# Cross-attention scores: hi/lo split of queries and keys repacked into one key plane with half-height correction matmuls, with the semaphores to match

A Trainium2 kernel in raw Bass, reviewed for correctness before it was run.

## The reference

~~~python
import numpy as np
import jax
import jax.numpy as jnp
def _softmax(x, axis=-1):
    return jax.nn.softmax(x, axis=axis)
def _gelu(x):
    return jax.nn.gelu(x, approximate=True)
def _silu(x):
    return jax.nn.silu(x)
def _sigmoid(x):
    return jax.nn.sigmoid(x)
def _layernorm(x, axis=-1, eps=1e-05):
    m = jnp.mean(x, axis=axis, keepdims=True)
    v = jnp.var(x, axis=axis, keepdims=True)
    return (x - m) / jnp.sqrt(v + eps)
def _scatter_add(tgt, idx, src, axis=0):
    return tgt.at[idx].add(src)
def _segment_sum(src, seg, n):
    return jax.ops.segment_sum(src, seg, n)
kernel_name = 'mk_decoder_preln_d1_seqx_r4_f9e012'
def setup_inputs(seed: int=0):
    np.random.seed(seed)
    _w = jnp.asarray
    def _rec_inputs():
        import jax
        import jax.numpy as jnp
        _rk = jax.random.key(seed)
        x = -0.0002928 + 1 * jax.random.normal(jax.random.fold_in(_rk, 1), (1, 2048, 256), jnp.float32)
        _lenS = 2048 - jax.random.randint(jax.random.fold_in(_rk, 7), (1,), 0, max(1, 2048 // 4) + 1, jnp.int32)
        _lenS2 = 1601 - jax.random.randint(jax.random.fold_in(_rk, 8), (1,), 0, max(1, 1601 // 4) + 1, jnp.int32)
        _ctx_1024P = jax.random.normal(jax.random.fold_in(_rk, 11), (1, 16, 256), jnp.float32)
        _ctx_1024c = jax.random.dirichlet(jax.random.fold_in(_rk, 511), 0.3 * jnp.ones((16,), jnp.float32), (1, 1601))
        _ctx_1024t = jnp.einsum('bsk,bkd->bsd', _ctx_1024c, _ctx_1024P)
        _ctx_1024t = _ctx_1024t * jax.lax.rsqrt(jnp.mean(jnp.square(_ctx_1024t)) + 1e-12) * 0.953939
        ctx_1024 = -1.39393e-06 + 0.999914 * (_ctx_1024t + 0.3 * jax.random.normal(jax.random.fold_in(_rk, 611), (1, 1601, 256), jnp.float32))
        _validS = jnp.arange(2048)[None, :] < _lenS[:, None]
        _validS2 = jnp.arange(1601)[None, :] < _lenS2[:, None]
        _causal = jnp.tril(jnp.ones((2048, 2048), dtype=bool))
        mask_BxSxS2_bf1 = jnp.ones((1, 2048, 1601), dtype=bool)
        return (x, ctx_1024, mask_BxSxS2_bf1)
    x, ctx_1024, mask_BxSxS2_bf1 = _rec_inputs()
    def _L0_attn_setup():
        import jax, jax.numpy as jnp
        import numpy as np
        HIDDEN = 256
        B, S = (8, 512)
        key = jax.random.key(seed)
        k1, k2, k3, k4 = jax.random.split(key, 4)
        gain = 1.2
        bound = gain * np.sqrt(6.0 / (HIDDEN + HIDDEN))
        return {'hidden_states': jax.random.normal(k1, (B, S, HIDDEN), dtype=jnp.float32), 'Wq': jax.random.uniform(k2, (HIDDEN, HIDDEN), jnp.float32, -bound, bound), 'bq': jnp.zeros((HIDDEN,), jnp.float32), 'Wv': jax.random.uniform(k3, (HIDDEN, HIDDEN), jnp.float32, -bound, bound), 'bv': jnp.zeros((HIDDEN,), jnp.float32), 'anomaly_matrix': jax.random.uniform(k4, (HIDDEN, HIDDEN), jnp.float32, -2.0, 2.0)}
    _L0_attn_all = _L0_attn_setup()
    _L0_attn_in = {k: v for k, v in _L0_attn_all.items() if k in ('Wq', 'bq', 'Wv', 'bv', 'anomaly_matrix')}
    del _L0_attn_all
    def _L0_xattn_setup():
        import jax, jax.numpy as jnp
        import numpy as np
        DIM = 256
        HEAD_DIM = 64
        NUM_HEADS = DIM // HEAD_DIM
        SCALE = HEAD_DIM ** (-0.5)
        key = jax.random.key(seed)
        k_x, k_ctx, k_wq, k_wkv, k_wo = jax.random.split(key, 5)
        B, N, M = (2, 512, 512)
        x = jax.random.normal(k_x, (B, N, DIM), dtype=jnp.float32)
        context = jax.random.normal(k_ctx, (B, M, DIM), dtype=jnp.float32)
        mask = jnp.ones((B, N, M), dtype=bool)
        s = DIM ** (-0.5)
        Wq = jax.random.normal(k_wq, (DIM, DIM), dtype=jnp.float32) * s
        Wkv = jax.random.normal(k_wkv, (DIM, 2 * DIM), dtype=jnp.float32) * s
        Wo = jax.random.normal(k_wo, (DIM, DIM), dtype=jnp.float32) * s
        return {'x': x, 'context': context, 'mask': mask, 'Wq': Wq, 'Wkv': Wkv, 'Wo': Wo}
    _L0_xattn_all = _L0_xattn_setup()
    _L0_xattn_in = {k: v for k, v in _L0_xattn_all.items() if k in ('Wq', 'Wkv', 'Wo')}
    del _L0_xattn_all
    def _L0_ffn_setup():
        import jax, jax.numpy as jnp
        import numpy as np
        D_MODEL = 256
        D_FF = 1024
        N_EXPERTS = 4
        key = jax.random.key(seed)
        ks = jax.random.split(key, 8)
        s_in = 1.0 / np.sqrt(D_MODEL)
        s_ff = 1.0 / np.sqrt(D_FF)
        x = jax.random.normal(ks[0], (4, 512, D_MODEL), dtype=jnp.float32)
        W1 = jax.random.uniform(ks[1], (N_EXPERTS, D_MODEL, D_FF), jnp.float32, -s_in, s_in)
        b1 = jax.random.uniform(ks[2], (N_EXPERTS, D_FF), jnp.float32, -s_in, s_in)
        W2 = jax.random.uniform(ks[3], (N_EXPERTS, D_FF, D_MODEL), jnp.float32, -s_ff, s_ff)
        b2 = jax.random.uniform(ks[4], (N_EXPERTS, D_MODEL), jnp.float32, -s_ff, s_ff)
        Wg = jax.random.uniform(ks[5], (D_MODEL, N_EXPERTS), jnp.float32, -s_in, s_in)
        bg = jax.random.uniform(ks[6], (N_EXPERTS,), jnp.float32, -s_in, s_in)
        return {'x': x, 'W1': W1, 'b1': b1, 'W2': W2, 'b2': b2, 'Wg': Wg, 'bg': bg}
    _L0_ffn_all = _L0_ffn_setup()
    _L0_ffn_in = {k: v for k, v in _L0_ffn_all.items() if k in ('W1', 'b1', 'W2', 'b2', 'Wg', 'bg')}
    del _L0_ffn_all
    return {'x': x, 'ctx_1024': ctx_1024, 'mask_BxSxS2_bf1': mask_BxSxS2_bf1, 'L0_attn_Wq': _L0_attn_in['Wq'], 'L0_attn_bq': _L0_attn_in['bq'], 'L0_attn_Wv': _L0_attn_in['Wv'], 'L0_attn_bv': _L0_attn_in['bv'], 'L0_attn_anomaly_matrix': _L0_attn_in['anomaly_matrix'], 'L0_xattn_Wq': _L0_xattn_in['Wq'], 'L0_xattn_Wkv': _L0_xattn_in['Wkv'], 'L0_xattn_Wo': _L0_xattn_in['Wo'], 'L0_ffn_W1': _L0_ffn_in['W1'], 'L0_ffn_b1': _L0_ffn_in['b1'], 'L0_ffn_W2': _L0_ffn_in['W2'], 'L0_ffn_b2': _L0_ffn_in['b2'], 'L0_ffn_Wg': _L0_ffn_in['Wg'], 'L0_ffn_bg': _L0_ffn_in['bg']}
def reference(x, ctx_1024, mask_BxSxS2_bf1, L0_attn_Wq, L0_attn_bq, L0_attn_Wv, L0_attn_bv, L0_attn_anomaly_matrix, L0_xattn_Wq, L0_xattn_Wkv, L0_xattn_Wo, L0_ffn_W1, L0_ffn_b1, L0_ffn_W2, L0_ffn_b2, L0_ffn_Wg, L0_ffn_bg):
    import jax
    import jax.numpy as jnp
    def _L0_attn_ref(hidden_states, Wq, bq, Wv, bv, anomaly_matrix):
        import jax, jax.numpy as jnp
        import numpy as np
        HIDDEN = 256
        B, S = (8, 512)
        input_norm = jnp.linalg.norm(hidden_states, axis=-1, keepdims=True)
        scaled = hidden_states / (input_norm + 1e-09)
        q = jnp.einsum('bsh,oh->bso', scaled, Wq) + bq
        v = jnp.einsum('bsh,oh->bso', scaled, Wv) + bv
        tq = jnp.einsum('bsh,hk->bsk', q, anomaly_matrix)
        scores = jnp.einsum('bsh,bth->bst', q, tq) / jnp.sqrt(jnp.float32(HIDDEN))
        probs = jax.nn.softmax(scores, axis=-1)
        ctx = jnp.einsum('bst,bth->bsh', probs, v)
        return ctx * input_norm
    def _L0_xattn_ref(x, context, mask, Wq, Wkv, Wo):
        import jax, jax.numpy as jnp
        import numpy as np
        DIM = 256
        HEAD_DIM = 64
        NUM_HEADS = DIM // HEAD_DIM
        SCALE = HEAD_DIM ** (-0.5)
        B, N, C = x.shape
        M = context.shape[1]
        H, D = (NUM_HEADS, HEAD_DIM)
        q = (x @ Wq).reshape(B, N, H, D).transpose(0, 2, 1, 3)
        kv = (context @ Wkv).reshape(B, M, 2, H, D).transpose(2, 0, 3, 1, 4)
        k, v = (kv[0], kv[1])
        attn = jnp.einsum('bhnd,bhmd->bhnm', q, k) * SCALE
        attn = jnp.where(mask[:, None, :, :], attn, -jnp.inf)
        attn = jax.nn.softmax(attn, axis=-1)
        out = jnp.einsum('bhnm,bhmd->bhnd', attn, v)
        out = out.transpose(0, 2, 1, 3).reshape(B, N, C)
        return out @ Wo
    def _L0_ffn_ref(x, W1, b1, W2, b2, Wg, bg):
        import jax, jax.numpy as jnp
        import numpy as np
        D_MODEL = 256
        D_FF = 1024
        N_EXPERTS = 4
        gate_logits = jnp.einsum('bld,de->ble', x, Wg) + bg
        idx = jnp.argmax(jax.nn.softmax(gate_logits, axis=-1), axis=-1)
        h = jnp.einsum('bld,edf->belf', x, W1) + b1[None, :, None, :]
        h = jax.nn.gelu(h, approximate=False)
        y = jnp.einsum('belf,efd->beld', h, W2) + b2[None, :, None, :]
        onehot = jax.nn.one_hot(idx, N_EXPERTS, dtype=x.dtype)
        out = jnp.einsum('beld,ble->bld', y, onehot)
        return out
    x = x + _L0_attn_ref(_layernorm(x, axis=-1), L0_attn_Wq, L0_attn_bq, L0_attn_Wv, L0_attn_bv, L0_attn_anomaly_matrix)
    x = x + _L0_xattn_ref(_layernorm(x, axis=-1), ctx_1024, mask_BxSxS2_bf1, L0_xattn_Wq, L0_xattn_Wkv, L0_xattn_Wo)
    x = x + _L0_ffn_ref(_layernorm(x, axis=-1), L0_ffn_W1, L0_ffn_b1, L0_ffn_W2, L0_ffn_b2, L0_ffn_Wg, L0_ffn_bg)
    return x
_drawn_inputs = setup_inputs
def setup_inputs(seed=0):
    import zlib
    import numpy as np
    out = dict(_drawn_inputs(seed))
    spreads = {'L0_attn_bq': (0.0, 0.727), 'L0_attn_bv': (0.0, 0.1)}
    factors = {'L0_attn_Wq': 5.042,
     'L0_attn_Wv': 2.858,
     'L0_attn_anomaly_matrix': 4.824,
     'L0_ffn_b1': 8.0,
     'L0_ffn_b2': 6.19,
     'L0_ffn_bg': 3.29}
    for name, (base, spread) in spreads.items():
        noise = np.random.default_rng([zlib.crc32(name.encode()), seed]).standard_normal(out[name].shape)
        drawn = base * np.exp(spread * noise) if base else spread * noise
        out[name] = jnp.asarray(drawn.astype(out[name].dtype))
    for name, factor in factors.items():
        out[name] = (out[name] * factor).astype(out[name].dtype)
    return out
~~~

## The kernel before

This version passed the check below.

Parts that the change does not touch are left out, as marked.

~~~python
from contextlib import ExitStack
import numpy as np
import concourse.bass as bass
from concourse import mybir
ALU = mybir.AluOpType
ACT = mybir.ActivationFunctionType
AX = mybir.AxisListType
F32 = mybir.dt.float32
F32R = mybir.dt.float32r
F16 = mybir.dt.float16
BF16 = mybir.dt.bfloat16
U8 = mybir.dt.uint8
I32 = mybir.dt.int32
U32 = mybir.dt.uint32
P = 128
N = 2048
D = 256
C = D // P
T = N // P
M = 1601
H = 4
HD = D // H
KB = 402
MP = 4 * KB
MC = -(-M // P)
MLAST = M - (MC - 1) * P
NB = N // 512
E = 4
DF = 1024
FC = DF // P
EPS = 1e-5
PAD_BIAS = -3.38e38
MAX_CAP = 3.0e38
MASKED = 3.4e38
REGION = N + P
SPARE = E * REGION
REC = D + 4
BLOCKS = T + E - 1
XROWS = SPARE + E * P
V_TOP = 4096.0
XHALF = 2 * 512
RING = 4
NOBODY = 65536.0
NG = -(-MC // 4)
XG = [range(4 * g, min(4 * g + 4, MC)) for g in range(NG)]
BANKS = {("x", 2, 2): 0, ("x", 2, 3): 1, ("xn",): 2, ("x", 3, 0): 0, ("xq",): 2, ("qs",): 2,
# ... lines 47 to 59 left out
def emit(nc, io, ctx):
    def sb(name, shape, dt, on=None):
        return (on or ctx).enter_context(nc.sbuf_tensor(name, shape, dt))
    def sem(name):
        return ctx.enter_context(nc.semaphore(name))
    u_dram = nc.dram_tensor("u_dram", [T, P, 2 * C, P], F32, kind="Internal").ap()
    rows_dram = nc.dram_tensor("rows_dram", [XROWS, REC], F32, kind="Internal").ap()
    scores = ctx.enter_context(nc.psum_tensor("scores", [P, 4, 512], F32))
    flip = ctx.enter_context(nc.psum_tensor("flip", [P, 3, 512], F32))
    self_out = flip[:, 2, :]
    cross_out = ctx.enter_context(nc.psum_tensor("cross_out", [P, 512], F32))
# ... lines 71 to 129 left out
    v_tmp = sb("v_tmp", [P, 2, D], F32, pro)
    stats_pro = sb("stats_pro", [P, T, 6], F32, pro)
    mv_pro = sb("mv_pro", [P, T, 2], F32, pro)
    var_eps = sb("var_eps", [P, T], F32, pro)
    rstd_pro = sb("rstd_pro", [P, T], F32, pro)
    std_pro = sb("std_pro", [P, T], F32, pro)
    norm_eps = sb("norm_eps", [P, T], F32, pro)
    norm_inv = sb("norm_inv", [P, T], F32, pro)
    row_scale = sb("row_scale", [P, T], F32, pro)
    bq_col = sb("bq_col", [P, C], F32, pro)
    bv_row = sb("bv_row", [P, D], F32, pro)
    pro.close()
    keys_cross = sb("keys_cross", [P, 2, H, MP], F32R, keep)
    vals_cross = sb("vals_cross", [P, MC, H, 2, HD], F16, keep)
    pro2 = ExitStack()
    w2_raw = sb("w2_raw", [P, 4, C, D], F32, pro2)
    wk_dup = sb("wk_dup", [P, 2, C, H, 2, HD], F32R, pro2)
    wv_cross = sb("wv_cross", [P, 2, C, D], F32R, pro2)
    ctx_raw = sb("ctx_raw", [P, C, KB], F32, pro2)
    ctx_t = sb("ctx_t", [P, 2, C, MP], F32R, pro2)
    v_f32 = sb("v_f32", [P, MC, D], F32, pro2)
    v_max = sb("v_max", [P, 2, 4], F32, pro2)
    v_top = sb("v_top", [P, 2], F32, pro2)
    pro2.close()
    loop = ExitStack()
    u_tile = sb("u_tile", [P, 2 * C, P], F32R, loop)
    x_tile = sb("x_tile", [P, D], F32, loop)
    exp_self = sb("exp_self", [P, N], F32, loop)
    ps_self = sb("ps_self", [P, 4, 2, 512], F32R, loop)
    mask_tile = sb("mask_tile", [P, M], U8, loop)
    mask_bias = sb("mask_bias", [P, MP], BF16, loop)
    exp_cross = sb("exp_cross", [P, 2, MP], F32, loop)
    ps_cross = sb("ps_cross", [P, 4, 2, 512], F16, loop)
    x1 = sb("x1", [P, D], F32, loop)
    x1_old = sb("x1_old", [P, D], F32, loop)
    xn = sb("xn", [P, D], F32, loop)
    xt = sb("xt", [P, 2, C, P], F32R, loop)
    qs = sb("qs", [P, H, 2, HD], F32R, loop)
    qt = sb("qt", [P, H, P], F32R, loop)
    o_tile = sb("o_tile", [P, H, HD], F32, loop)
    ot = sb("ot", [P, 2, C, P], F32R, loop)
    xn3 = sb("xn3", [P, D], F32, loop)
    x3t = sb("x3t", [P, C, P], F32, loop)
    bs1 = sb("bs1", [P, 6], F32, loop)
    mv1 = sb("mv1", [P, 2], F32, loop)
    rs1 = sb("rs1", [P, 2], F32, loop)
    bs3 = sb("bs3", [P, 6], F32, loop)
    mv3 = sb("mv3", [P, 2], F32, loop)
    rs3 = sb("rs3", [P, 2], F32, loop)
    norm_col = sb("norm_col", [P, 1], F32, loop)
    smax = sb("smax", [P, NB], F32, loop)
# ... lines 181 to 247 left out
    self_p_lo = sem("self_p_lo")
    self_p_used = sem("self_p_used")
    norm_ready = sem("norm_ready")
    coef_step = sem("coef_step")
    x1_ready = sem("x1_ready")
    stats1 = sem("stats1")
    rstd1 = sem("rstd1")
    xn_ready = sem("xn_ready")
    xn_flipped = sem("xn_flipped")
    xt_hi = sem("xt_hi")
    xt_lo = sem("xt_lo")
    q_ready = sem("q_ready")
    qs_hi = sem("qs_hi")
    qs_lo = sem("qs_lo")
    q_flipped = sem("q_flipped")
    qt_ready = sem("qt_ready")
    bias_ready = sem("bias_ready")
    cross_scores_ready = sem("cross_scores_ready")
    cross_max_half = sem("cross_max_half")
    cross_max_ready = sem("cross_max_ready")
    cross_exp_ready = sem("cross_exp_ready")
    cross_flipped = sem("cross_flipped")
    cross_p_hi = sem("cross_p_hi")
    cross_p_lo = sem("cross_p_lo")
    cross_p_used = sem("cross_p_used")
    o_summed = sem("o_summed")
    o_step = sem("o_step")
    o_ready = sem("o_ready")
# ... lines 276 to 333 left out
    f_stored = sem("f_stored")
    def bank(use):
        return BANKS[use]
    GROUPS = N // 512
# ... lines 338 to 340 left out
    CONSTANTS = 15
    MIDDLE = 5
# ... lines 343 to 358 left out
    def _(sp):
# ... lines 360 to 363 left out
        for g in range(1, 4):
            sp.dma_start(x_all[:, 4 * g:4 * g + 4, :], x_rows[:, 4 * g:4 * g + 4, :]).then_inc(x_rows_loaded[g], 16)
        sp.dma_start(bq_col[:, :], io["bq"].rearrange("(c p) -> p c", p=P), allow_slow_non_contiguous=True).then_inc(biases_loaded, 16)
        sp.dma_start(bv_row[:, :], bass.AP(io["bv"].tensor, 0, [[0, P], [1, D]])).then_inc(biases_loaded, 16)
        sp.dma_start(bg_row[:, :], bass.AP(io["bg"].tensor, 0, [[0, P], [1, E]])).then_inc(biases_loaded, 16)
# ... lines 369 to 444 left out
    def _(pool):
# ... lines 446 to 536 left out
        def blocks(b, k):
# ... lines 538 to 549 left out
            if k >= 1:
# ... lines 551 to 554 left out
                pool.indirect_dma_start(out=io["out"][:, :],
                                        out_offset=bass.IndirectOffsetOnAxis(ap=who[:, (k - 1) % RING, 0:1], axis=0),
                                        in_=out_f[:, (k - 1) % 2, :], in_offset=None, bounds_check=last_row,
                                        oob_is_err=False).wait_op(constants_set, CONSTANTS, "sem-ge").then_inc(f_stored, 16)
        run_blocks(pool, blocks)
    @block.tensor
    def _(pe):
        def three(out, lhs, rhs, first=True, last=True):
            n = 0
            for c in range(C):
# ... lines 565 to 579 left out
        def flip_x_pro(g):
            for c in range(C):
# ... lines 582 to 584 left out
                for n in range(4):
                    tr = pe.transpose(flip[:, c, n * P:(n + 1) * P], x_all[:, 4 * g + n, c * P:(c + 1) * P], ident[:, :])
                tr.then_inc(pro_flipped, 1)
        flip_x_pro(0)
        for g in range(GROUPS):
# ... lines 590 to 607 left out
        for m in range(MC):
            rows = P if m < MC - 1 else MLAST
            if m == 0:
                pe.wait_ge(cross_w_lo, 2)
            pe.wait_ge(ctx_lo, (m * P + rows - 1) // KB + 1)
            if m >= 2:
                pe.wait_ge(cross_v_copied, m - 1)
            three(flip[0:rows, m % 2, 0:D], lambda a, c: ctx_t[:, a, c, m * P:m * P + rows],
                  lambda b, c: wv_cross[:, b, c, :]).then_inc(cross_v_ready, 1)
        for g in range(4):
            for h in range(H):
                if g:
                    pe.wait_ge(cross_k_lo, H * (g - 1) + h + 1)
                elif h < 2:
                    pe.wait_ge(pro_q_lo, C * GROUPS)
                else:
                    pe.wait_ge(pro_v_biased, 4 * GROUPS)
                three(scores[:, h, 0:KB], lambda a, c: wk_dup[:, a, c, h, :, :],
                      lambda b, c: ctx_t[:, b, c, g * KB:(g + 1) * KB]).then_inc(cross_k_ready, 1)
        pe.wait_ge(cross_k_lo, 4 * H)
        def self_scores(j, k, n):
            if n == 0:
                pe.wait_ge(u_loaded, 16 * (j + 1))
            if k >= 2:
                pe.wait_ge(cross_max_half if n < 2 else cross_max_ready, 4 * (j - 1))
            elif k == 1:
                pe.wait_ge(self_exp, 1 + n // 2)
            three(scores[:, n, :], lambda a, c: u_tile[:, a * C + c, :],
                  lambda b, c: keys_self[:, b, c, n * 512:(n + 1) * 512]).then_inc(scores_ready, 1)
        def self_flip(j, k, g):
# ... lines 638 to 640 left out
            for n in range(4):
                m = 4 * g + n
                tr = pe.transpose(flip[:, bank(use), n * P:(n + 1) * P], exp_self[:, m * P:(m + 1) * P], ident[:, :])
            tr.then_inc(self_flipped, 1)
        def self_values(j, k, g):
            pe.wait_ge(self_p_lo, 4 * j + g + 1)
            for n in range(4):
                m = 4 * g + n
                for a, b in ((0, 0), (0, 1), (1, 0)):
                    mm = pe.matmul(self_out[:, 0:D], ps_self[:, g, a, n * P:(n + 1) * P], vals_self[:, m, b, :],
                                   start=(m == 0 and a == 0 and b == 0), stop=(m == T - 1 and a == 1))
            mm.then_inc(self_p_used, 1)
        def cross_scores(j, k, h, half):
            if h == 0 and half == 0:
                pe.wait_ge(qt_ready, j)
            if h == 0 and k < T:
                pe.wait_ge(self_exp, 2 * j + half + 1)
            if h > 0 or k >= T:
                pe.wait_ge(cross_max_ready if half else cross_max_half, 4 * (j - 1) + h)
            for n in (2 * half, 2 * half + 1):
                for part in range(2):
                    mm = pe.matmul(scores[:, n, 0:KB], qt[:, h, :], keys_cross[:, part, h, n * KB:(n + 1) * KB],
                                   start=(part == 0), stop=(part == 1))
            mm.then_inc(cross_scores_ready, 1)
        def cross_flip(j, k, h, g):
            use = ("x", h, g)
            t = j - stage_of(use)
            if g % 2 == 0:
                pe.wait_ge(cross_exp_ready, 8 * t + 2 * h + g // 2 + 1)
            for n, m in enumerate(XG[g]):
                rows = P if m < MC - 1 else MLAST
                tr = pe.transpose(flip[0:rows, bank(use), n * P:(n + 1) * P], exp_cross[:, h % 2, m * P:m * P + rows], ident[:, :])
            tr.then_inc(cross_flipped, 1)
        def cross_values(j, k, h, g):
            t = j - (2 if (h, g) in ((2, 0), (2, 1)) else stage_of(("x", h, g)))
            pe.wait_ge(cross_p_lo, 16 * t + 4 * h + g + 1)
            if h == 0 and g == 0 and k >= 2:
                pe.wait_ge(o_summed, t)
            for n, m in enumerate(XG[g]):
# ... lines 680 to 682 left out
                mm = pe.matmul(cross_out[:, h * P:h * P + HD], ps_cross[0:rows, g, 1, n * P:(n + 1) * P],
                               vals_cross[0:rows, m, h, 0, :], start=False, stop=(m == MC - 1), skip_group_check=True)
            mm.then_inc(cross_p_used, 1)
        def small(use, j, k, ready, value, filled, work):
            pe.wait_ge(ready, value)
            work(flip[:, bank(use), :]).then_inc(filled, 1)
        def flip_row(src):
            def work(out):
                for c in range(C):
                    tr = pe.transpose(out[:, c * P:(c + 1) * P], src[:, c * P:(c + 1) * P], ident[:, :])
                return tr
            return work
        def flip_queries(out):
            for h in range(H):
                tr = pe.transpose(out[:, h * P:(h + 1) * P], qs[:, h, :, :].bitcast(F32), ident[:, :])
            return tr
        def gate(out):
            for c in range(C):
                mm = pe.matmul(out[:, 0:E], x3t[:, c, :], wg[:, c, :], start=(c == 0), stop=(c == C - 1))
            return mm
        def rank(out):
            pe.matmul(out[:, 0:E], below[:, :], onehot16[:, :], start=True, stop=True)
            return pe.matmul(out[:, E:2 * E], ones[:, :], onehot16[:, :], start=True, stop=True)
        def body(j, k):
            a, b, c = k < T, 1 <= k <= T, k >= 2
            if a:
                self_scores(j, k, 0)
# ... lines 710 to 728 left out
            if c:
                pe.wait_ge(cross_p_lo, 16 * j - 21)
                cross_flip(j, k, 3, 0)
            if b:
                pe.wait_ge(xt_lo, j)
                small(("xq",), j, k, xt_lo, j, q_ready,
                      lambda out: three(out[:, 0:D], lambda a, c: xt[:, a, c, :], lambda b, c: wq_cross[:, b, c, :]))
            if a:
                self_scores(j, k, 3)
            if c:
                cross_values(j, k, 2, 0)
            if b:
                pe.wait_ge(qs_lo, j)
                small(("qs",), j, k, qs_lo, j, q_flipped, flip_queries)
            if c:
                cross_values(j, k, 2, 1)
                cross_values(j, k, 2, 2)
                cross_values(j, k, 2, 3)
                pe.wait_ge(cross_p_lo, 16 * j - 20)
                cross_flip(j, k, 3, 1)
                if k == T + 1:
                    pe.wait_ge(cross_p_lo, 16 * j - 22)
                else:
                    pe.wait_ge(qt_ready, j)
                cross_flip(j, k, 3, 2)
                cross_values(j, k, 3, 0)
            if b:
                cross_scores(j, k, 0, 0)
            if a:
                if k == 1:
                    pe.wait_ge(self_p_lo, 4 * j)
                elif k > 0:
                    pe.wait_ge(cross_p_lo, 16 * j - 19)
                self_flip(j, k, 0)
            if c:
                cross_values(j, k, 3, 1)
                pe.wait_ge(cross_p_lo, 16 * j - 18)
                cross_flip(j, k, 3, 3)
            if a:
                if k == 1:
                    pe.wait_ge(qt_ready, j)
                elif k > 0:
                    pe.wait_ge(cross_p_lo, 16 * j - 17)
                self_flip(j, k, 1)
            if b:
                cross_scores(j, k, 0, 1)
            if c:
                cross_values(j, k, 3, 2)
            if a:
                pe.wait_ge(self_p_lo, 4 * j + 1)
                self_flip(j, k, 2)
            if b:
                cross_scores(j, k, 1, 0)
# ... lines 782 to 866 left out
        def flip_x(b, k):
            pe.wait_ge(f_xn, b + 1)
            for c in range(C):
                tr = pe.transpose(self_out[:, c * P:(c + 1) * P], xn_f[:, c * P:(c + 1) * P], ident[:, :])
            tr.then_inc(f_x_flipped, 1)
        def blocks(b, k):
            if k == 0:
                flip_x(0, 0)
            if k >= 1:
                for n in range(2):
                    pe.wait_ge(f_gelu, 2 * (b - 1) + n + 1)
                    for c in range(4):
                        f = 4 * n + c
                        tr = pe.transpose(flip[:, n, c * P:(c + 1) * P], hidden[:, f * P:(f + 1) * P], ident[:, :])
                    tr.then_inc(f_h_flipped, 1)
            if k < BLOCKS:
                if k == 0:
# ... lines 884 to 891 left out
            if k >= 1:
# ... lines 893 to 897 left out
                for f in range(FC):
                    if f % 4 == 0:
                        pe.wait_ge(f_ht_lo, 2 * (b - 1) + f // 4 + 1)
                    for a, p in ((0, 0), (0, 1), (1, 0)):
                        mm = pe.matmul(cross_out[:, 0:D], ht[:, a, f, :], w2s[:, p, f, bass.ds(off2, D)],
                                       start=(f == 0 and a == 0 and p == 0), stop=(f == FC - 1 and a == 1))
                mm.then_inc(f_y, 1)
        run_blocks(pe, blocks)
    @block.scalar
    def _(act):
        def copy(out, in_, **kw):
            return act.activation(out, in_, ACT.Copy, **kw)
        act.wait_ge(self_w_loaded, 16 * 3)
        for n in range(3):
            copy(w_self[:, n, 0, :, :], w_raw[:, n, :, :]).then_inc(self_w_hi, 1)
        def u_hi(g):
            for o in range(C):
# ... lines 915 to 918 left out
                act.activation(u_out[:, :, o, :], out[:, :].rearrange("p (t s) -> p t s", t=4), ACT.Copy,
                               scale=1.0 / 16.0).then_inc(u_hi_ready, 1)
        def xt_hi_pro(g):
            for c in range(C):
                act.wait_ge(pro_flipped, C * g + c + 1)
                if g >= 2:
                    act.wait_ge(pro_v_ready, 4 * (g - 1))
                    act.wait_ge(pro_q_ready, C * (g - 1))
                copy(xt_pro[:, g % 2, 0, c, :], flip[:, c, :]).then_inc(pro_xt_hi, 1)
        xt_hi_pro(0)
        act.wait_ge(biases_loaded, 64)
        for g in range(GROUPS):
# ... lines 931 to 936 left out
            for n in range(4):
                act.wait_ge(pro_v_biased, 4 * g + n + 1)
                copy(vals_self[:, 4 * g + n, 0, :], v_tmp[:, n % 2, :]).then_inc(pro_v_hi, 1)
            u_hi(g)
            if g == 0:
                act.wait_ge(cross_w_loaded, 64)
                for dup in range(2):
                    copy(wk_dup[:, 0, :, :, dup, :], w2_raw[:, 0, :, :].rearrange("p c (h d) -> p c h d", h=H)).then_inc(cross_w_hi, 1)
                for n, w in ((1, wv_cross), (2, wq_cross), (3, wo_cross)):
                    copy(w[:, 0, :, :], w2_raw[:, n, :, :]).then_inc(cross_w_hi, 1)
            act.wait_ge(ctx_loaded, 16 * (g + 1))
            act.wait_ge(v_scale_step, 1)
            copy(ctx_t[:, 0, :, g * KB:min((g + 1) * KB, M)], ctx_raw[:, :, 0:min(KB, M - g * KB)]).then_inc(ctx_hi, 1)
        for m in range(MC):
            rows = P if m < MC - 1 else MLAST
            act.wait_ge(cross_v_ready, m + 1)
            act.wait_ge(v_pool_step, 1)
            copy(v_f32[0:rows, m, :], flip[0:rows, m % 2, 0:D]).then_inc(cross_v_copied, 1)
        act.wait_ge(u_stored, 16 * GROUPS)
        act.wait_ge(u_lo_ready, C * GROUPS)
        act.wait_ge(pro_v_lo, 4 * GROUPS)
        for g in range(4):
            for h in range(H):
                act.wait_ge(cross_k_ready, H * g + h + 1)
                copy(keys_cross[:, 0, h, g * KB:(g + 1) * KB], scores[:, h, 0:KB]).then_inc(cross_k_hi, 1)
                if g >= 2:
                    for m in value_chunks(H * (g - 2) + h):
                        act.wait_ge(v_scale_step, 4)
                        act.activation(vals_cross[:, m, :, 0, :], v_f32[:, m, :].rearrange("p (h d) -> p h d", h=H), ACT.Copy,
                                       scale=v_scale[:, 0:1]).then_inc(cross_v_hi, 1)
        copy(barrier[:, 0:1], ident[:, 0:1]).then_inc(prologue_done, 1)
        act.wait_ge(prologue_done, 3)
        def weights_hi(n):
            e = n % E
            act.wait_ge(w_loaded[n % 2], 16 * (n // 2 + 1))
            if n < E:
                copy(w1s[:, 0, :, e * DF:(e + 1) * DF], w_stage[:, n % 2, :].rearrange("p (c n) -> p c n", c=C)).then_inc(w_hi, 1)
            else:
                act.wait_ge(cross_p_used, 16 * T)
                copy(w2s[:, 0, :, e * D:(e + 1) * D], w_stage[:, n % 2, :].rearrange("p (c n) -> p c n", c=FC)).then_inc(w_hi, 1)
        def cross_hi(j, k, h, g):
            use = ("x", h, g)
# ... lines 979 to 984 left out
            if not (k == 1 and h == 0):
                act.wait_ge(cross_p_used, 16 * t + 4 * h + g - 3)
            copy(ps_cross[0:rows, g, 0, 0:w], flip[0:rows, bank(use), 0:w]).then_inc(cross_p_hi, 1)
        def self_hi(j, k, g):
            act.wait_ge(self_flipped, 4 * j + g + 1)
            if k >= 1:
                act.wait_ge(self_p_used, 4 * j + g - 3)
            copy(ps_self[:, g, 0, :], flip[:, bank(("s", g)), :]).then_inc(self_p_hi, 1)
        def body(j, k):
            a, b, c = k < T, 1 <= k <= T, k >= 2
            if k == T + 1:
                act.activation(barrier[:, 1:2], ident[:, 0:1], ACT.Gelu).then_inc(gelu_table, 1)
            if c:
                cross_hi(j, k, 2, 2)
            if b:
                act.wait_ge(xn_flipped, j)
                copy(xt[:, 0, :, :], flip[:, bank(("xn",)), 0:D].rearrange("p (c s) -> p c s", c=C)).then_inc(xt_hi, 1)
            if c:
                cross_hi(j, k, 2, 3)
            if k == T:
                weights_hi(0)
            if b:
                act.wait_ge(q_ready, j)
                if k >= 2:
                    act.wait_ge(q_flipped, j - 1)
                copy(qs[:, :, 0, :], flip[:, bank(("xq",)), 0:D].rearrange("p (h d) -> p h d", h=H)).then_inc(qs_hi, 1)
            if c:
                cross_hi(j, k, 3, 0)
            if b:
                act.wait_ge(q_flipped, j)
                if k >= 2:
                    act.wait_ge(cross_scores_ready, 8 * (j - 1))
                act.activation(qt[:, :, :], flip[:, bank(("qs",)), :].rearrange("p (h s) -> p h s", h=H), ACT.Copy,
                               scale=HD ** -0.5).then_inc(qt_ready, 1)
            if a:
                self_exps(j, k, 0)
            if c:
                cross_hi(j, k, 3, 1)
                cross_hi(j, k, 3, 2)
            if a:
                self_exps(j, k, 1)
                self_hi(j, k, 0)
            if c:
                cross_hi(j, k, 3, 3)
            if k == T:
                weights_hi(1)
# ... lines 1031 to 1039 left out
            if c:
                act.wait_ge(o_flipped, j - 1)
                copy(ot[:, 0, :, :], flip[:, bank(("o",)), 0:D].rearrange("p (c s) -> p c s", c=C)).then_inc(ot_hi, 1)
            if k == T + 1:
                weights_hi(5)
# ... lines 1045 to 1057 left out
            if c:
                act.wait_ge(x3_flipped, j - 1)
                if k > 2:
                    act.wait_ge(gate_ready, j - 2)
                copy(x3t[:, :, :], flip[:, bank(("x3",)), 0:D].rearrange("p (c s) -> p c s", c=C)).then_inc(x3t_ready, 1)
            if b:
                cross_hi(j, k, 1, 2)
# ... lines 1065 to 1068 left out
            if b:
# ... lines 1070 to 1073 left out
                cross_exp(j, k, 3, 1)
        def self_exps(j, k, half):
            if half == 0:
                act.wait_ge(self_max, j + 1)
# ... lines 1078 to 1081 left out
            act.activation(exp_self[:, half * N // 2:(half + 1) * N // 2].rearrange("p (n s) -> p n s", n=NB // 2),
                           scores[:, banks, :], ACT.Exp, bias=sneg[:, 0:1],
                           accum_out=sden[:, half:half + 1]).then_inc(self_exp, 1)
        def cross_exp(j, k, h, half):
            if half == 0:
                act.wait_ge(cross_max_ready, 4 * (j - 1) + h + 1)
# ... lines 1088 to 1090 left out
            act.activation(exp_cross[:, h % 2, cols], exp_cross[:, h % 2, cols], ACT.Exp, bias=xneg[:, h % 2, 1:2],
                           scale=-1.0, accum_out=xden[:, half, h:h + 1]).then_inc(cross_exp_ready, 1)
        run_pipeline(act, body)
        copy(barrier[:, 0:1], ident[:, 0:1]).then_inc(attention_done, 1)
        for n in (E + 2, E + 3):
            weights_hi(n)
        act.wait_ge(attention_done, 3)
        def blocks(b, k):
            def x_hi_f(b):
                act.wait_ge(f_x_flipped, b + 1)
                copy(xt_f[:, 0, :, :], self_out[:, 0:D].rearrange("p (c s) -> p c s", c=C)).then_inc(f_xt_hi, 1)
            def gelu(b, n):
                act.wait_ge(f_bias, 2 * b + n + 1)
                cols = slice(n * 512, (n + 1) * 512)
                act.activation(hidden[:, cols], hidden[:, cols], ACT.Gelu).then_inc(f_gelu, 1)
            if k == 0:
                x_hi_f(0)
            if k >= 1:
                for n in range(2):
                    act.wait_ge(f_h_flipped, 2 * (b - 1) + n + 1)
                    if k >= 2:
                        act.wait_ge(f_y, b - 1)
                    copy(ht[:, 0, 4 * n:4 * n + 4, :], flip[:, n, :].rearrange("p (c s) -> p c s", c=4)).then_inc(f_ht_hi, 1)
            if k < BLOCKS:
                gelu(b, 0)
# ... lines 1116 to 1121 left out
    def _(dve):
        def low(out, full, hi):
            return dve.tensor_tensor(out, full, hi, ALU.subtract)
        def statistics_pro(g):
# ... lines 1126 to 1134 left out
        def scale_rows(g):
# ... lines 1136 to 1139 left out
            dve.wait_ge(norm_step, 4 * g + 1)
            dve.tensor_scalar(norm_eps[:, cols], norms[:, cols], 1e-9, None, ALU.add).then_inc(norm_step, 1)
            dve.wait_ge(norm_step, 4 * g + 2)
            dve.reciprocal(norm_inv[:, cols], norm_eps[:, cols]).then_inc(norm_step, 1)
            dve.wait_ge(norm_step, 4 * g + 3)
            dve.tensor_tensor(row_scale[:, cols], norm_inv[:, cols], rstd_pro[:, cols], ALU.mult).then_inc(norm_step, 1)
            dve.wait_ge(norm_step, 4 * g + 4)
            for t in range(4 * g, 4 * g + 4):
                dve.tensor_scalar(x_all[:, t, :], x_all[:, t, :], mv_pro[:, t, 0:1], row_scale[:, t:t + 1],
                                  ALU.subtract, ALU.mult).then_inc(rows_scaled, 1)
        def xt_lo_pro(g):
            for c in range(C):
                dve.wait_ge(pro_xt_hi, C * g + c + 1)
                low(xt_pro[:, g % 2, 1, c, :], flip[:, c, :], xt_pro[:, g % 2, 0, c, :].bitcast(F32)).then_inc(pro_xt_lo, 1)
        def u_lo(g):
            for o in range(C):
                dve.wait_ge(u_hi_ready, C * g + o + 1)
                out = self_out if o == 0 else cross_out
                dve.scalar_tensor_tensor(out=u_out[:, :, C + o, :], in0=out[:, :].rearrange("p (t s) -> p t s", t=4),
                                         scalar=1.0 / 16.0, in1=u_out[:, :, o, :].bitcast(F32), op0=ALU.mult,
                                         op1=ALU.subtract).then_inc(u_lo_ready, 1)
        dve.memset(ctx_t[:, :, :, M:MP].bitcast(F32), 0.0).then_inc(v_scale_step, 1)
        statistics_pro(0)
        for n in range(3):
            if n == 1:
                scale_rows(0)
            dve.wait_ge(self_w_hi, n + 1)
            low(w_self[:, n, 1, :, :], w_raw[:, n, :, :], w_self[:, n, 0, :, :].bitcast(F32)).then_inc(self_w_lo, 1)
            if n == 1:
                xt_lo_pro(0)
# ... lines 1170 to 1172 left out
        for g in range(GROUPS):
# ... lines 1174 to 1207 left out
            if g == 1:
                for n, w in ((1, wv_cross), (2, wq_cross), (3, wo_cross)):
                    dve.wait_ge(cross_w_hi, 2 + n)
                    low(w[:, 1, :, :], w2_raw[:, n, :, :], w[:, 0, :, :].bitcast(F32)).then_inc(cross_w_lo, 1)
            dve.wait_ge(ctx_hi, g + 1)
            cols = slice(g * KB, min((g + 1) * KB, M))
            low(ctx_t[:, 1, :, cols], ctx_raw[:, :, 0:min(KB, M - g * KB)], ctx_t[:, 0, :, cols].bitcast(F32)).then_inc(ctx_lo, 1)
        dve.wait_ge(u_stored, 16 * GROUPS)
        for g in range(4):
            for h in range(H):
                if g == 0:
                    dve.wait_ge(cross_v_copied, MC)
                    dve.tensor_reduce(v_max[:, 0, h:h + 1], v_f32[:, MC * h // H:MC * (h + 1) // H, :], AX.XY, ALU.max,
                                      apply_absolute_value=True).then_inc(v_max_part, 1)
                dve.wait_ge(cross_k_hi, H * g + h + 1)
                cols = slice(g * KB, (g + 1) * KB)
                low(keys_cross[:, 1, h, cols], scores[:, h, 0:KB], keys_cross[:, 0, h, cols].bitcast(F32)).then_inc(cross_k_lo, 1)
                if g == 1 and h == H - 1:
                    dve.wait_ge(v_pool_step, 2)
                    dve.tensor_reduce(v_top[:, 0:1], v_max[:, 1, :], AX.X, ALU.max).then_inc(v_top_ready, 1)
                    dve.wait_ge(v_top_ready, 1)
                    dve.tensor_scalar(v_top[:, 1:2], v_top[:, 0:1], 1e-30, 1.0 / V_TOP, ALU.max, ALU.mult).then_inc(v_scale_step, 1)
                    dve.wait_ge(v_scale_step, 2)
                    dve.tensor_copy(v_scale[:, 1:2], v_top[:, 1:2]).then_inc(v_scale_step, 1)
                    dve.reciprocal(v_scale[:, 0:1], v_top[:, 1:2]).then_inc(v_scale_step, 1)
                if g >= 2:
                    for m in value_chunks(H * (g - 2) + h):
                        dve.wait_ge(cross_v_hi, m + 1)
                        dve.wait_ge(v_scale_step, 4)
# ... lines 1237 to 1239 left out
        dve.wait_ge(cross_v_lo, MC)
        dve.wait_ge(cross_k_lo, 4 * H)
        dve.tensor_copy(barrier[:, 1:2], ident[:, 0:1]).then_inc(prologue_done, 2)
        dve.wait_ge(prologue_done, 3)
        def weights_lo(n, part=None):
            e = n % E
            dve.wait_ge(w_hi, n + 1)
# ... lines 1247 to 1255 left out
        def cross_lo(j, k, h, g):
            use = ("x", h, g)
            t = j - stage_of(use)
            w = len(XG[g]) * P
            rows = P if g < NG - 1 else MLAST
            dve.wait_ge(cross_p_hi, 16 * t + 4 * h + g + 1)
            low(ps_cross[0:rows, g, 1, 0:w], flip[0:rows, bank(use), 0:w], ps_cross[0:rows, g, 0, 0:w]).then_inc(cross_p_lo, 1)
        def self_lo(j, k, g):
            dve.wait_ge(self_p_hi, 4 * j + g + 1)
            low(ps_self[:, g, 1, :], flip[:, bank(("s", g)), :], ps_self[:, g, 0, :].bitcast(F32)).then_inc(self_p_lo, 1)
        def part_max(j, k, n):
            dve.wait_ge(scores_ready, 4 * j + n + 1)
            dve.tensor_reduce(smax[:, n:n + 1], scores[:, n, :], AX.X, ALU.max).then_inc(max_part, 1)
        def cross_max(j, k, h, half):
            dve.wait_ge(cross_scores_ready, 8 * (j - 1) + 2 * h + half + 1)
            if half == 0:
                if h == 0:
                    dve.wait_ge(bias_ready, j)
                if h >= 2 or k >= 2:
                    dve.wait_ge(cross_flipped, 16 * (j - 1) + 4 * (h - 1))
            else:
                dve.wait_ge(cross_max_half, 4 * (j - 1) + h + 1)
            cols = slice(2 * half * KB, 2 * (half + 1) * KB)
            dve.tensor_tensor_reduce(exp_cross[:, h % 2, cols].rearrange("p (n s) -> p n s", n=2),
                                     scores[:, 2 * half:2 * half + 2, 0:KB],
                                     mask_bias[:, cols].rearrange("p (n s) -> p n s", n=2), -1.0,
                                     xneg[:, h % 2, 0:1] if half else MAX_CAP, ALU.add, ALU.min,
                                     xneg[:, h % 2, half:half + 1]).wait_op(constants_set, CONSTANTS, "sem-ge").then_inc(cross_max_ready if half else cross_max_half, 1)
        def body(j, k):
            a, b, c = k < T, 1 <= k <= T, k >= 2
# ... lines 1286 to 1291 left out
            if b:
                dve.wait_ge(xt_hi, j)
                low(xt[:, 1, :, :], flip[:, bank(("xn",)), 0:D].rearrange("p (c s) -> p c s", c=C),
                    xt[:, 0, :, :].bitcast(F32)).then_inc(xt_lo, 1)
            if a:
                part_max(j, k, 1)
                part_max(j, k, 2)
            if c:
                cross_lo(j, k, 2, 3)
            if k == T:
                weights_lo(0)
            if b:
                dve.wait_ge(qs_hi, j)
                low(qs[:, :, 1, :], flip[:, bank(("xq",)), 0:D].rearrange("p (h d) -> p h d", h=H),
                    qs[:, :, 0, :].bitcast(F32)).then_inc(qs_lo, 1)
            if a:
                part_max(j, k, 3)
                dve.wait_ge(max_part, 4 * j + 4)
                dve.tensor_reduce(sneg[:, 0:1], smax[:, :], AX.X, ALU.max, negate=True).then_inc(self_max, 1)
            if c:
                dve.wait_ge(cross_exp_ready, 8 * (j - 1))
                dve.tensor_tensor(xcoef[:, 2, :], xden[:, 0, :], xden[:, 1, :], ALU.add).then_inc(o_step, 1)
                dve.wait_ge(o_step, 3 * (j - 1) - 2)
                dve.reciprocal(xcoef[:, 0, :], xcoef[:, 2, :]).then_inc(o_step, 1)
                dve.wait_ge(o_step, 3 * (j - 1) - 1)
                dve.tensor_scalar(xcoef[:, 1, :], xcoef[:, 0, :], v_scale[:, 1:2], None, ALU.mult).then_inc(o_step, 1)
                cross_lo(j, k, 3, 0)
# ... lines 1319 to 1334 left out
            if c:
# ... lines 1336 to 1340 left out
                dve.tensor_tensor(o_tile[:, :, :], o_tile[:, :, :],
                                  xcoef[:, 1, :].unsqueeze(2).broadcast_to([P, H, HD]), ALU.mult).then_inc(o_ready, 1)
            if b:
                cross_max(j, k, 1, 0)
# ... lines 1345 to 1362 left out
            if c:
                dve.wait_ge(wo_ready, j - 1)
                dve.wait_ge(record_filled, j - 1)
                dve.tensor_tensor(record[:, 0:D], flip[:, bank(("wo",)), 0:D], record[:, 0:D], ALU.add).then_inc(x2_ready, 1)
                dve.wait_ge(x2_ready, j - 1)
                dve.bn_stats(bs3[:, :], record[:, 0:D]).then_inc(stats3, 1)
# ... lines 1369 to 1437 left out
        def pad_rows():
# ... lines 1439 to 1442 left out
            dve.tensor_copy(pad_i[:, :, :], pad_f[:, :, :]).then_inc(pad_dest_i, 1)
        def gates(j, k, part):
            def after(n):
                dve.wait_ge(gate_step, 6 * (j - 2) + n)
            if part == 0:
                dve.wait_ge(gate_ready, j - 1)
                dve.tensor_tensor(logits[:, :], flip[:, bank(("gate",)), 0:E], bg_row[:, :], ALU.add).then_inc(logits_ready, 1)
                dve.wait_ge(logits_ready, j - 1)
                dve.tensor_reduce(gsc[:, 0, 0:1], logits[:, :], AX.X, ALU.max).then_inc(gate_step, 1)
# ... lines 1452 to 1574 left out
def kernel(**inputs):
# ... lines 1576 to 1602 left out
    for name, a in laid_out.items():
        arrays[name] = _np.ascontiguousarray(a)
        io[name] = nc.dram_tensor(name, arrays[name].shape, _mybir.dt.from_np(arrays[name].dtype), kind="ExternalInput").ap()
    io["out"] = nc.dram_tensor("out", (N, D), F32, kind="ExternalOutput").ap()
# ... lines 1607 to 1610 left out
~~~

## The change

The change replaces the two full-height matmuls per key block with one full-height matmul and one 64-row matmul. Each 402-column key block stores its high part in one 64-partition half and its low part in the other, alternating by block. Queries are duplicated before the flip and split after it, so the first matmul gives q_hi·(k_hi + k_lo) and the second adds q_lo·k_hi. The two 64-row corrections of a pair land on different row groups and can overlap, and `keys_cross` takes half the SBUF.

~~~diff
--- before.py
+++ after.py
@@ -138,9 +138,9 @@
     row_scale = sb("row_scale", [P, T], F32, pro)
     bq_col = sb("bq_col", [P, C], F32, pro)
     bv_row = sb("bv_row", [P, D], F32, pro)
     pro.close()
-    keys_cross = sb("keys_cross", [P, 2, H, MP], F32R, keep)
+    keys_cross = sb("keys_cross", [P, H, MP], F32R, keep)
     vals_cross = sb("vals_cross", [P, MC, H, 2, HD], F16, keep)
     pro2 = ExitStack()
     w2_raw = sb("w2_raw", [P, 4, C, D], F32, pro2)
     wk_dup = sb("wk_dup", [P, 2, C, H, 2, HD], F32R, pro2)
@@ -163,10 +163,10 @@
     x1 = sb("x1", [P, D], F32, loop)
     x1_old = sb("x1_old", [P, D], F32, loop)
     xn = sb("xn", [P, D], F32, loop)
     xt = sb("xt", [P, 2, C, P], F32R, loop)
-    qs = sb("qs", [P, H, 2, HD], F32R, loop)
-    qt = sb("qt", [P, H, P], F32R, loop)
+    q_pair = sb("q_pair", [P, H, 2, HD], F32, loop)
+    qt = sb("qt", [P, 2, H, P], F32R, loop)
     o_tile = sb("o_tile", [P, H, HD], F32, loop)
     ot = sb("ot", [P, 2, C, P], F32R, loop)
     xn3 = sb("xn3", [P, D], F32, loop)
     x3t = sb("x3t", [P, C, P], F32, loop)
@@ -256,12 +256,12 @@
     xn_flipped = sem("xn_flipped")
     xt_hi = sem("xt_hi")
     xt_lo = sem("xt_lo")
     q_ready = sem("q_ready")
-    qs_hi = sem("qs_hi")
-    qs_lo = sem("qs_lo")
+    q_copied = sem("q_copied")
     q_flipped = sem("q_flipped")
-    qt_ready = sem("qt_ready")
+    qt_hi = sem("qt_hi")
+    qt_lo = sem("qt_lo")
     bias_ready = sem("bias_ready")
     cross_scores_ready = sem("cross_scores_ready")
     cross_max_half = sem("cross_max_half")
     cross_max_ready = sem("cross_max_ready")
@@ -651,18 +651,20 @@
                                    start=(m == 0 and a == 0 and b == 0), stop=(m == T - 1 and a == 1))
             mm.then_inc(self_p_used, 1)
         def cross_scores(j, k, h, half):
             if h == 0 and half == 0:
-                pe.wait_ge(qt_ready, j)
+                pe.wait_ge(qt_lo, j)
             if h == 0 and k < T:
                 pe.wait_ge(self_exp, 2 * j + half + 1)
             if h > 0 or k >= T:
                 pe.wait_ge(cross_max_ready if half else cross_max_half, 4 * (j - 1) + h)
-            for n in (2 * half, 2 * half + 1):
-                for part in range(2):
-                    mm = pe.matmul(scores[:, n, 0:KB], qt[:, h, :], keys_cross[:, part, h, n * KB:(n + 1) * KB],
-                                   start=(part == 0), stop=(part == 1))
-            mm.then_inc(cross_scores_ready, 1)
+            pair = (2 * half, 2 * half + 1)
+            for n in pair:
+                pe.matmul(scores[:, n, 0:KB], qt[:, 0, h, :], keys_cross[:, h, n * KB:(n + 1) * KB], start=True, stop=False)
+            for n in pair:
+                half_rows = slice(HD * (n % 2), HD * (n % 2) + HD)
+                pe.matmul(scores[:, n, 0:KB], qt[half_rows, 1, h, :], keys_cross[half_rows, h, n * KB:(n + 1) * KB],
+                          start=False, stop=True).then_inc(cross_scores_ready, 1)
         def cross_flip(j, k, h, g):
             use = ("x", h, g)
             t = j - stage_of(use)
             if g % 2 == 0:
@@ -693,9 +695,9 @@
                 return tr
             return work
         def flip_queries(out):
             for h in range(H):
-                tr = pe.transpose(out[:, h * P:(h + 1) * P], qs[:, h, :, :].bitcast(F32), ident[:, :])
+                tr = pe.transpose(out[:, h * P:(h + 1) * P], q_pair[:, h, :, :], ident[:, :])
             return tr
         def gate(out):
             for c in range(C):
                 mm = pe.matmul(out[:, 0:E], x3t[:, c, :], wg[:, c, :], start=(c == 0), stop=(c == C - 1))
@@ -737,10 +739,9 @@
                 self_scores(j, k, 3)
             if c:
                 cross_values(j, k, 2, 0)
             if b:
-                pe.wait_ge(qs_lo, j)
-                small(("qs",), j, k, qs_lo, j, q_flipped, flip_queries)
+                small(("qs",), j, k, q_copied, j, q_flipped, flip_queries)
             if c:
                 cross_values(j, k, 2, 1)
                 cross_values(j, k, 2, 2)
                 cross_values(j, k, 2, 3)
@@ -748,9 +749,9 @@
                 cross_flip(j, k, 3, 1)
                 if k == T + 1:
                     pe.wait_ge(cross_p_lo, 16 * j - 22)
                 else:
-                    pe.wait_ge(qt_ready, j)
+                    pe.wait_ge(qt_lo, j)
                 cross_flip(j, k, 3, 2)
                 cross_values(j, k, 3, 0)
             if b:
                 cross_scores(j, k, 0, 0)
@@ -765,9 +766,9 @@
                 pe.wait_ge(cross_p_lo, 16 * j - 18)
                 cross_flip(j, k, 3, 3)
             if a:
                 if k == 1:
-                    pe.wait_ge(qt_ready, j)
+                    pe.wait_ge(qt_lo, j)
                 elif k > 0:
                     pe.wait_ge(cross_p_lo, 16 * j - 17)
                 self_flip(j, k, 1)
             if b:
@@ -957,9 +958,9 @@
         act.wait_ge(pro_v_lo, 4 * GROUPS)
         for g in range(4):
             for h in range(H):
                 act.wait_ge(cross_k_ready, H * g + h + 1)
-                copy(keys_cross[:, 0, h, g * KB:(g + 1) * KB], scores[:, h, 0:KB]).then_inc(cross_k_hi, 1)
+                copy(keys_cross[:, h, g * KB:(g + 1) * KB], scores[:, h, 0:KB]).then_inc(cross_k_hi, 1)
                 if g >= 2:
                     for m in value_chunks(H * (g - 2) + h):
                         act.wait_ge(v_scale_step, 4)
                         act.activation(vals_cross[:, m, :, 0, :], v_f32[:, m, :].rearrange("p (h d) -> p h d", h=H), ACT.Copy,
@@ -1006,17 +1007,17 @@
             if b:
                 act.wait_ge(q_ready, j)
                 if k >= 2:
                     act.wait_ge(q_flipped, j - 1)
-                copy(qs[:, :, 0, :], flip[:, bank(("xq",)), 0:D].rearrange("p (h d) -> p h d", h=H)).then_inc(qs_hi, 1)
+                act.activation(q_pair[:, :, :, :], flip[:, bank(("xq",)), 0:D].rearrange("p (h d) -> p h d", h=H)
+                               .unsqueeze(2).broadcast_to([P, H, 2, HD]), ACT.Copy, scale=HD ** -0.5).then_inc(q_copied, 1)
             if c:
                 cross_hi(j, k, 3, 0)
             if b:
                 act.wait_ge(q_flipped, j)
                 if k >= 2:
-                    act.wait_ge(cross_scores_ready, 8 * (j - 1))
-                act.activation(qt[:, :, :], flip[:, bank(("qs",)), :].rearrange("p (h s) -> p h s", h=H), ACT.Copy,
-                               scale=HD ** -0.5).then_inc(qt_ready, 1)
+                    act.wait_ge(cross_scores_ready, 16 * (j - 1))
+                copy(qt[:, 0, :, :], flip[:, bank(("qs",)), :].rearrange("p (h s) -> p h s", h=H)).then_inc(qt_hi, 1)
             if a:
                 self_exps(j, k, 0)
             if c:
                 cross_hi(j, k, 3, 1)
@@ -1220,9 +1221,11 @@
                     dve.tensor_reduce(v_max[:, 0, h:h + 1], v_f32[:, MC * h // H:MC * (h + 1) // H, :], AX.XY, ALU.max,
                                       apply_absolute_value=True).then_inc(v_max_part, 1)
                 dve.wait_ge(cross_k_hi, H * g + h + 1)
                 cols = slice(g * KB, (g + 1) * KB)
-                low(keys_cross[:, 1, h, cols], scores[:, h, 0:KB], keys_cross[:, 0, h, cols].bitcast(F32)).then_inc(cross_k_lo, 1)
+                low_rows = slice(0, HD) if g % 2 else slice(HD, P)
+                low(keys_cross[low_rows, h, cols], scores[low_rows, h, 0:KB],
+                    keys_cross[low_rows, h, cols].bitcast(F32)).then_inc(cross_k_lo, 1)
                 if g == 1 and h == H - 1:
                     dve.wait_ge(v_pool_step, 2)
                     dve.tensor_reduce(v_top[:, 0:1], v_max[:, 1, :], AX.X, ALU.max).then_inc(v_top_ready, 1)
                     dve.wait_ge(v_top_ready, 1)
@@ -1266,9 +1269,9 @@
         def part_max(j, k, n):
             dve.wait_ge(scores_ready, 4 * j + n + 1)
             dve.tensor_reduce(smax[:, n:n + 1], scores[:, n, :], AX.X, ALU.max).then_inc(max_part, 1)
         def cross_max(j, k, h, half):
-            dve.wait_ge(cross_scores_ready, 8 * (j - 1) + 2 * h + half + 1)
+            dve.wait_ge(cross_scores_ready, 16 * (j - 1) + 4 * h + 2 * half + 2)
             if half == 0:
                 if h == 0:
                     dve.wait_ge(bias_ready, j)
                 if h >= 2 or k >= 2:
@@ -1300,11 +1303,11 @@
                 cross_lo(j, k, 2, 3)
             if k == T:
                 weights_lo(0)
             if b:
-                dve.wait_ge(qs_hi, j)
-                low(qs[:, :, 1, :], flip[:, bank(("xq",)), 0:D].rearrange("p (h d) -> p h d", h=H),
-                    qs[:, :, 0, :].bitcast(F32)).then_inc(qs_lo, 1)
+                dve.wait_ge(qt_hi, j)
+                low(qt[:, 1, :, :], flip[:, bank(("qs",)), :].rearrange("p (h s) -> p h s", h=H),
+                    qt[:, 0, :, :].bitcast(F32)).then_inc(qt_lo, 1)
             if a:
                 part_max(j, k, 3)
                 dve.wait_ge(max_part, 4 * j + 4)
                 dve.tensor_reduce(sneg[:, 0:1], smax[:, :], AX.X, ALU.max, negate=True).then_inc(self_max, 1)
~~~

## The check

The check is the build for the chip, then a run in the instruction-level simulator with its race detector on. The run must end, and the outputs must be finite and agree with the reference within bounds. The ways it can end:

A. it passes
B. a data race: two accesses to the same memory (SBUF, PSUM or DRAM) that nothing orders, a PSUM bank conflict among them
C. a semaphore race: a wait that different increments can meet, or an increment or clear that is not ordered with a wait and can change what the wait sees
D. deadlock or hang: instructions wait on each other for ever, whether the build finds the cycle, the simulator stops, or the run times out
E. NaN or inf turns up in an output or on the way
F. wrong values: finite, but they differ from the reference by more than the check allows
G. a read of memory that was never written or still holds another tile's data, or an access out of bounds
H. the build refuses the kernel: no space, an operand or instruction that the hardware rules do not allow, or a check of the builder such as low-precision accumulation
I. the chip stops the program with an error

## The review, before the run

**Algebra and layout: safe.** For odd g, `low_rows` is 0..63, so the high part stays in 64..127. `half_rows` for odd n is 64..127, which matches, and even blocks mirror this. The product lo·lo is dropped, which is negligible. The 1/8 scale is exact. Both operands of the short matmul start at the same partition, 0 or 64.

**In-place key split: safe.** ScalarE writes all rows (`cross_k_hi`). VectorE then overwrites `low_rows` at identical addresses (`cross_k_lo`). PE waits `cross_k_lo, 4 * H`, which also covers the untouched half transitively.

**PSUM: safe.** The pair writes banks n and n+1, and each bank gets start=True and then stop=True. The two row tiles never share a bank.

**`cross_scores_ready` counts: safe.** There are 2 increments per call, 4 per head and 16 per block. VectorE waits `16 * (j - 1) + 4 * h + 2 * half + 2`, so h=0, half=0 needs 2 and h=3, half=1 needs 16. ScalarE's reuse wait on `qt` is `16 * (j - 1)`. VectorE's write of `qt[:, 1]` follows through `qt_hi`.

**Flip bank 2 (xq, then qs): safe.** Only ScalarE reads xq now, so `q_copied` suffices before the flip overwrites it. Both readers of qs finish before `qt_lo`. PE waits for that before `cross_flip(3, 2)`, and at k == 1 before `self_flip(1)`. `q_pair` reuse is held by `q_flipped, j - 1`.

**Deadlock: none found.** VectorE now stops on `qt_hi` where it stopped on `qs_hi`.
- ScalarE first needs `cross_hi(3, 0)`, which needs `cross_p_used` 16j-23.
- That is `cross_values(2, 0)`, which PE issues before the query flip.
- It waits on `cross_p_lo` 16j-23, a split belonging to the previous trip.
- PE needs no VectorE step later than the `qt_lo` point before it flips.

**SBUF addresses: least trusted.** The buffers are overlaid by stack order. `pro.close()` runs, then `keys_cross` and `vals_cross` take the freed space, and `pro2` is allocated after them. Bytes per partition:
- `keys_cross` before: 2·4·1608·4 = 51,456; after: 25,728.
- `vals_cross`: 13·4·2·64·2 = 13,312.
- `pro2` therefore started 64,768 bytes above the base of `pro`, and now starts at 39,040.

The size of `pro` must be inferred from indexing, because part of its allocation is not shown:
- `xt_pro` 16,384, `x_all` 16,384, `w_self` 12,288, `u_out` 8,192, `w_raw` 6,144, `v_tmp` 2,048.
- Statistics, columns and `bv_row`: about 1,900.

The total is about 63,400, which just fits under the old 64,768 and not under 39,040. Even without `x_all` it is about 47,000.

The two sets are live together. In the group loop at g == 0, ScalarE writes `copy(wk_dup[:, 0, ...` and the high part of `wv_cross`. `ctx_raw` and `ctx_t` are filled once per group. Groups 1 to 3 still use `xt_pro`, `w_self`, `u_out`, `v_tmp` and `bv_row`.

ScalarE's full-count waits on `u_stored`, `u_lo_ready` and `pro_v_lo` stand only in front of the `keys_cross` copies. This suggests that only `keys_cross` and `vals_cross` were meant to lie over `pro`. No wait is added for `w2_raw`, `wk_dup`, `wv_cross` or `ctx_raw`. With the estimated sizes, `w2_raw` occupies 39,040–47,232, `wk_dup` ends at 55,424, `wv_cross` at 59,520 and `ctx_raw` at 62,736. All of these lie inside `pro`. A DMA or ScalarE write there is unordered with prologue reads and writes of the same bytes.

The FFN buffers that reuse this area (`w2s`, perhaps `w_stage`) also move against the loop buffers. `w_stage` could now meet `exp_cross` while it is live.

Clobbered prologue data would also give wrong values, but the race detector should report first. The remaining doubt is the unseen part of the allocation list.

A 0.22, B 0.62, C 0.02, D 0.02, E 0.02, F 0.05, G 0.02, H 0.03, I 0.00

Forecast: B

## The result

The version failed with a data race.

~~~text
RaceCondition: Single-core race (core 0)
WRITE(ctx_raw) without proper synchronization with prior op READ(stats_pro) which is DVE instruction #6, but this WRITE is only synchronized with DVE instructions through #0. The current op is SDMA packets on HWDGE queue of SP (qSPDynamicHW) engines 0,1,2,3,4,5,6,7,8,9,10,11,12,13,14,15 (#15 on engine 0).
Prior Instruction I-6653 : DVE BNStatsAggregate wait:S[pro_stats]>=4 out=[dt.float32@mv_pro_set:[[32, 128], [1, 2]]] in=[dt.float32@stats_pro_set:[[96, 128], [1, 6]]]  update:S[pro_stats]++1
Current Instruction I-67 :  SP DMACopy out=[dt.float32@ctx_raw_set:[[804, 128], [402, 2], [1, 402]]] in=[dt.float32@ctxT_set:[[1601, 128], [204928, 2], [1, 402]]] queue=qSPDynamicHW mode=Copy oob_is_err=True cce_op=AluOpType.bypass single_packet=False ant_dge_precooked=True  update:S[ctx_loaded]+=16
~~~

## The repair

A later version passed the same check. Against the failing version:

~~~diff
--- before.py
+++ after.py
@@ -134,18 +134,20 @@
     rstd_pro = sb("rstd_pro", [P, T], F32, pro)
     std_pro = sb("std_pro", [P, T], F32, pro)
     norm_eps = sb("norm_eps", [P, T], F32, pro)
     norm_inv = sb("norm_inv", [P, T], F32, pro)
     row_scale = sb("row_scale", [P, T], F32, pro)
     bq_col = sb("bq_col", [P, C], F32, pro)
     bv_row = sb("bv_row", [P, D], F32, pro)
     pro.close()
     keys_cross = sb("keys_cross", [P, H, MP], F32R, keep)
+    qt = sb("qt", [P, 2, H, P], F32R, keep)
+    apart = sb("apart", [P, H * MP - 2 * H * P], F32, keep)
     vals_cross = sb("vals_cross", [P, MC, H, 2, HD], F16, keep)
     pro2 = ExitStack()
     w2_raw = sb("w2_raw", [P, 4, C, D], F32, pro2)
     wk_dup = sb("wk_dup", [P, 2, C, H, 2, HD], F32R, pro2)
     wv_cross = sb("wv_cross", [P, 2, C, D], F32R, pro2)
     ctx_raw = sb("ctx_raw", [P, C, KB], F32, pro2)
     ctx_t = sb("ctx_t", [P, 2, C, MP], F32R, pro2)
     v_f32 = sb("v_f32", [P, MC, D], F32, pro2)
     v_max = sb("v_max", [P, 2, 4], F32, pro2)
@@ -159,19 +161,18 @@
     mask_tile = sb("mask_tile", [P, M], U8, loop)
     mask_bias = sb("mask_bias", [P, MP], BF16, loop)
     exp_cross = sb("exp_cross", [P, 2, MP], F32, loop)
     ps_cross = sb("ps_cross", [P, 4, 2, 512], F16, loop)
     x1 = sb("x1", [P, D], F32, loop)
     x1_old = sb("x1_old", [P, D], F32, loop)
     xn = sb("xn", [P, D], F32, loop)
     xt = sb("xt", [P, 2, C, P], F32R, loop)
     q_pair = sb("q_pair", [P, H, 2, HD], F32, loop)
-    qt = sb("qt", [P, 2, H, P], F32R, loop)
     o_tile = sb("o_tile", [P, H, HD], F32, loop)
     ot = sb("ot", [P, 2, C, P], F32R, loop)
     xn3 = sb("xn3", [P, D], F32, loop)
     x3t = sb("x3t", [P, C, P], F32, loop)
     bs1 = sb("bs1", [P, 6], F32, loop)
     mv1 = sb("mv1", [P, 2], F32, loop)
     rs1 = sb("rs1", [P, 2], F32, loop)
     bs3 = sb("bs3", [P, 6], F32, loop)
     mv3 = sb("mv3", [P, 2], F32, loop)
~~~

## Which parts matter

Each of these was run through the same check:

- only the part of the repair at lines 143 to 143 (from `vals_cross = sb("vals_cross", [P, MC, H, 2, HD], F16, keep)`) of the failing version: was refused by the build ("ValueError: Tensor name 'qt' already used (TensorDebugInfo(tensor_name='qt', format='NHCW', shape=VecI64([128, 2, 4, 128]))) /   line 1612, in kernel: build(nc, io) /   line 59, in build: emit(nc, io, ctx)")

## Why

The fault is a change of addresses, and it comes from one line: `keys_cross = sb("keys_cross", [P, H, MP], F32R, keep)`. The buffers are stacked by allocation order. `pro.close()` frees the prologue set, `keys_cross` and `vals_cross` take its place, and the `pro2` set follows. Buffers from `pro` and `pro2` are in use together during the prologue, and no wait added for the overlap orders them, so the layout relies on `pro2` starting above the end of `pro`.

Bytes per partition, counted from the start of `keys_cross`:
- Before the change: `keys_cross` 2·4·1608·4 = 51,456, plus `vals_cross` 13,312, so `pro2` starts at 64,768.
- After it: 25,728 + 13,312 = 39,040.
- `w2_raw` (8,192), `wk_dup` (8,192) and `wv_cross` (4,096) follow, so `ctx_raw` covers 59,520 to 62,736. Before, it began at 85,248.

The end of `pro` is partly on lines not shown. The review's sizes (`xt_pro`, `x_all`, `w_self`, `u_out`, `w_raw`, `v_tmp`) add up to 61,440, which would put the 384 bytes of `stats_pro` at 61,440 to 61,824, inside the new `ctx_raw`. The message names exactly that pair, so it agrees with the estimate.

The order of events follows. VectorE runs `statistics_pro(0)`, and a `BNStatsAggregate` reads `stats_pro` as DVE instruction #6. SP issues the load into `ctx_raw`, which is ordered with VectorE only through #0. Its increment, `ctx_loaded`, tells later readers that the data has arrived. Nothing makes the load wait for the statistics, and none was needed while the two buffers were apart. The detector reports the write against the earlier read. Other overlaps that follow from the same arithmetic, such as `w2_raw` and `wk_dup` with prologue buffers, were not reached by the message.

The repair works on allocation alone. It adds two buffers to `keep` between `keys_cross` and `vals_cross`: `qt` (2·4·128·4 = 4,096 bytes) and `apart`, of `H * MP - 2 * H * P` floats (21,632 bytes). Together they are 25,728 bytes, the size of the key plane that was removed. `vals_cross` and all of `pro2` return to the offsets of the version that passed. No shown line of the repair uses `apart`; it only holds the space. This cures the race, because the two accesses no longer share bytes. The price is that most of the SBUF saving becomes padding.

The space added below `vals_cross` and `pro2` is what matters. Moving `qt` from `loop` to `keep` puts a useful tensor into part of it. Placing `qt` over old prologue bytes is safe, since its writes come in the loop, after `prologue_done`. Deleting the `loop` copy of `qt` goes with this, because the build refuses a second tensor named `qt` here. The one part that was run kept that copy and was refused with `Tensor name 'qt' already used`. It therefore says nothing about the race.

Not settled:
- Whether a single pad of 25,728 bytes, with `qt` left in `loop`, would pass (not run; it also needs more room in `loop`).
- Whether a wait on SP before the `ctx_raw` load, with waits for every other overlap, would pass (not run).
- Which other collisions the detector would have reported next.

The repacked keys, the 64-row matmuls and the new semaphore counts are untouched by the repair, and the later version passed with them.

## On a chip

Yes: the DMA could land context values on layer-norm statistics that VectorE has not read yet, or VectorE could write statistics over context already loaded, and the output could be wrong; the skill names no error raised for this in SBUF. This rests on the overlapping addresses in the code and on the Trainium skill, "Trainium Architecture — The Big Picture", which calls unsynchronised access to the same memory by independent engines a real hazard. No chip run is shown, and how often it strikes would depend on timing.

## The review in hindsight

The review was right, and the deciding step was to work out bytes per partition for the whole stack instead of stopping at the lines that were edited. "`pro2` therefore started 64,768 bytes above the base of `pro`, and now starts at 39,040" gives the cause, and `ctx_raw` is on its list of buffers that fall inside `pro`. Its allocation estimate also places `stats_pro` inside the new `ctx_raw`, though it did not pair the two as the message does.

Reading the missing waits as a sign that only `keys_cross` and `vals_cross` were meant to lie over `pro` was sound. The repair puts `vals_cross` and `pro2` back at their old offsets; `qt` and `apart` now lie over `pro` as well, in the space the old key plane took.

One small gap is that the list ends at `ctx_raw`. By its own numbers `ctx_t` begins at 62,736, below the estimated end of `pro` at about 63,400, so the start of `ctx_t` belongs on the list too. The worry about `w_stage` meeting `exp_cross` was never worked out, and no run bears on it. The doubt left on passing was fair, since part of the allocation list is not shown.

## What to carry to other kernels

When a change shrinks a buffer in a stack of overlaid allocations, recompute the offset of every buffer allocated after it and compare them with all buffers still live from the freed set. The old size may have been the only thing keeping two live sets apart, with no semaphore behind it. A completion semaphore on a load serves the readers that wait on it; it does not protect whoever was using those bytes before. If the distance has to stay, reserve it explicitly, as the `apart` buffer does here.
